# A change to a kernel

A Trainium2 kernel in raw Bass. Each change is traced through the code before it is run; then its result is given, and at the end why.

## The inputs

From the reference program:

~~~python
kernel_name = 'mk_gps_d2_gnn_r8_18c931'
~~~

The reference program's inputs, by name, type and shape:

~~~text
x: float32 [6250, 256]
src: int32 [100000]
dst: int32 [100000]
edge_weight: float32 [100000]
L0_gnn_W_l: float32 [256, 256]
L0_gnn_b_l: float32 [256]
L0_gnn_W_r: float32 [256, 256]
L0_gnn_b_r: float32 [256]
L0_gnn_att: float32 [8, 32]
L0_gnn_bias: float32 [256]
L0_mix_Wq: float32 [256, 256]
L0_mix_bq: float32 [256]
L0_mix_Wk: float32 [256, 256]
L0_mix_bk: float32 [256]
L0_mix_Wv: float32 [256, 256]
L0_mix_bv: float32 [256]
L0_mix_Wfc: float32 [256, 256]
L0_mix_bfc: float32 [256]
L0_ffn_Wg: float32 [256, 8]
L0_ffn_bg: float32 [8]
L0_ffn_W1: float32 [8, 256, 512]
L0_ffn_b1: float32 [8, 512]
L0_ffn_W2: float32 [8, 512, 256]
L0_ffn_b2: float32 [8, 256]
L1_gnn_W1: float32 [256, 64]
L1_gnn_b1: float32 [64]
L1_gnn_W2: float32 [64, 256]
L1_gnn_b2: float32 [256]
L1_mix_w_qkv: float32 [256, 768]
L1_mix_b_qkv: float32 [768]
L1_mix_kln_g: float32 [32]
L1_mix_kln_b: float32 [32]
L1_mix_vln_g: float32 [32]
L1_mix_vln_b: float32 [32]
L1_mix_w1: float32 [256, 256]
L1_mix_b1: float32 [256]
L1_mix_w2: float32 [256, 256]
L1_mix_b2: float32 [256]
L1_ffn_gate_w: float32 [256, 8]
L1_ffn_gate_b: float32 [8]
L1_ffn_w1: float32 [8, 256, 1024]
L1_ffn_b1: float32 [8, 1024]
L1_ffn_w2: float32 [8, 1024, 256]
L1_ffn_b2: float32 [8, 256]
~~~

## The kernel

This version passes the check below. Parts that the changes do not touch are left out, as marked.

~~~python
from contextlib import ExitStack
import numpy as np
import concourse.bass as bass
from concourse import mybir
ALU = mybir.AluOpType
ACT = mybir.ActivationFunctionType
AX = mybir.AxisListType
F32 = mybir.dt.float32
BF16 = mybir.dt.bfloat16
I32 = mybir.dt.int32
U32 = mybir.dt.uint32
P = 128
N = 6250
D = 256
# ... lines 15 to 17 left out
KC = D // P
NB = (N + P - 1) // P
LAST = N - (NB - 1) * P
# ... lines 21 to 38 left out
EPS = 1e-5
SLOPE = 0.2
IN_RANGE = "the tables are made on the chip, every entry is a count bounded by the shapes"
MH = 64
NE = 8
# ... lines 44 to 46 left out
F1 = 1024
CAP = -(-5 * N // (4 * NE))
CT = (CAP + P - 1) // P
FMAX = 3.4028234e38
RW = 2 * D + 2
# ... lines 52 to 56 left out
        self.eng, self.sem, self.base, self.n, self.first = eng, sem, 0, 0, 0
    def did(self, ins):
        ins.then_inc(self.sem, 1)
        self.n += 1
    def sync(self):
        self.eng.wait_ge(self.sem, self.base + self.n)
# ... lines 63 to 65 left out
        self.base, self.n = self.first + k * self.per, 0
    def end(self, steps):
        assert self.n == self.per, (self.n, self.per)
        self.base, self.n = self.first + steps * self.per, 0
# ... lines 70 to 77 left out
    last = min(n for _, _, n in stages) // unroll
# ... lines 79 to 89 left out
def at_least(k, n):
    return not isinstance(k, int) or k >= n
class Chip:
    pass
def end_stage(nc, m):
    nc.clear_and_free_semaphores(m.live)
    m.live.clear()
    nc.all_engine_barrier()
def edge_steps(nc, m, a):
    with ExitStack() as ctx:
        def sb(name, shape, dt=F32):
            return ctx.enter_context(nc.sbuf_tensor("es_" + name, shape, dt))
# ... lines 102 to 111 left out
        ones = sb("ones", [1, P])
# ... lines 113 to 134 left out
        bank = [ps(f"bank{i}") for i in range(4)]
# ... lines 136 to 142 left out
        turned, turnedback, chain = m.sem("es_turned"), m.sem("es_turnedback"), m.sem("es_chain")
# ... lines 144 to 348 left out
    def sb(name, shape):
        return ctx.enter_context(nc.sbuf_tensor("pn_" + name, shape, F32))
# ... lines 351 to 364 left out
        def sb(name, shape, dt=F32):
            return ctx.enter_context(nc.sbuf_tensor("pn_" + name, shape, dt))
# ... lines 367 to 369 left out
        st = m.st
# ... lines 371 to 375 left out
        xt = sb("xt", [P, 2, D])
        xls = sb("xls", [P, 2, LW])
        bank = [ctx.enter_context(nc.psum_tensor(f"pn_bank{i}", [P, 512], F32)) for i in range(8)]
# ... lines 379 to 439 left out
                def normalise(k, u, r):
                    if at_least(k, 2):
                        dve.wait_ge(s["gram_made"], k - 1)
                    xk = x[:, k, :] if isinstance(k, int) else x[:, bass.ds(k, 1), :].rearrange("p a d -> p (a d)")
                    nc.vector.tensor_scalar(xn[:, u, 0:D], xk, m.mean[:, bass.ds(k, 1)], m.rstd[:, bass.ds(k, 1)],
                                            ALU.subtract, ALU.mult).then_inc(s["xn_ready"], 1)
# ... lines 446 to 459 left out
            def _(act):
                finish_stats(None, act, 1, nc, m, st, None, s["var"], s["std"])
                def evacuate(k, u, r):
                    act.wait_ge(s["xt_made"], k + 1)
                    if at_least(k, 2):
                        act.wait_ge(s["xr_made"], k - 1)
                        act.wait_ge(xt_stored[u], 16 * r)
                    nc.scalar.copy(xt[:, u, :], xt_ps[u][:, 0:D]).then_inc(s["xt_ready"], 1)
                pipeline(act, NB, 2, (0, evacuate))
# ... lines 469 to 481 left out
                def turn(k, u, r):
                    pe.wait_ge(s["xn_ready"], k + 1)
                    if at_least(k, 2):
                        pe.wait_ge(s["xt_ready"], k - 1)
                    for q in range(KC):
                        last = nc.tensor.transpose(xt_ps[u][:, q * P:(q + 1) * P], xn[:, u, q * P:(q + 1) * P], m.ident[:, :])
                    last.then_inc(s["xt_made"], 1)
# ... lines 489 to 508 left out
        def sb(name, shape, dt=F32):
            return ctx.enter_context(nc.sbuf_tensor("se_" + name, shape, dt))
        def ps(name, shape, dt=F32):
# ... lines 512 to 516 left out
        dlb, place = sb("dlb", [P, 2, GS * P], BF16), sb("place", [P, 1])
# ... lines 518 to 527 left out
        table = m.xl_d.rearrange("b p d -> (b p) d")
# ... lines 529 to 631 left out
def normalise_edges(nc, m, a):
    with ExitStack() as ctx:
        def sb(name, shape, dt=F32):
            return ctx.enter_context(nc.sbuf_tensor("ne_" + name, shape, dt))
# ... lines 636 to 639 left out
        bank = [ctx.enter_context(nc.psum_tensor(f"ne_bank{i}", [P, 512], F32)) for i in range(4)]
# ... lines 641 to 649 left out
            def _(pool):
                nc.gpsimd.memset(blank[:, :, 0:RW - 1], 0.0).then_inc(s["blank"], 1)
                nc.gpsimd.memset(blank[:, :, RW - 1:RW], 1.0e6).then_inc(s["blank"], 1)
# ... lines 653 to 741 left out
            def _(act):
                act.wait_ge(s["w"], 1)
                nc.scalar.activation(lnw[:, :], lnw[:, :], ACT.Ln).then_inc(s["ln"], 1)
                for q in range(4):
                    act.wait_ge(s["exps"], q + 1)
                    o = slice(q * CL // 4, (q + 1) * CL // 4)
                    nc.scalar.activation(al[:, o], al[:, o], ACT.Exp).then_inc(s["exped"], 1)
# ... lines 749 to 772 left out
def aggregate_edges(nc, m, a):
    with ExitStack() as ctx:
        def sb(name, shape, dt=F32):
            return ctx.enter_context(nc.sbuf_tensor("ae_" + name, shape, dt))
        v = sb("v", [P, 4, GS, AW])
        oh = sb("oh", [P, 2, GS, P])
        bank = [ctx.enter_context(nc.psum_tensor(f"ae_bank{i}", [P, 512], F32)) for i in range(8)]
        acc = m.big1[:, 0:NB * AW].rearrange("p (b d) -> p b d", d=AW)
        m.acc = acc
# ... lines 782 to 784 left out
        LOW = 1
# ... lines 786 to 818 left out
            def _(pool):
                def scale_high(g, w, r):
                    pool.wait_ge(landed[w], 32 * (r + 1))
                    x, ex = scaled(w, g, LOW, GS)
                    nc.gpsimd.tensor_tensor(x, x, ex, ALU.mult).then_inc(s["high_ready"], 1)
                pipeline(pool, NG, U, (0, scale_high))
# ... lines 825 to 864 left out
def of_block(t, k):
    return t[:, bass.ds(k, 1), :].rearrange("p a d -> p (a d)")
def expert_weights0(nc, m, ctx):
    FC = F0 // P
# ... lines 869 to 873 left out
    m.b2_0 = ctx.enter_context(nc.sbuf_tensor("b2_0", [P, NE, D], F32))
# ... lines 875 to 885 left out
def finish_attention(nc, m, a):
    with ExitStack() as ctx:
        def sb(name, shape, dt=F32):
            return ctx.enter_context(nc.sbuf_tensor("fa_" + name, shape, dt))
# ... lines 890 to 898 left out
        xs, xt = sb("xs", [P, 4, D]), sb("xt", [P, 4, D])
        xb, ga = sb("xb", [P, 2, D]), sb("ga", [P, 2, D])
        bank = [ctx.enter_context(nc.psum_tensor(f"fa_bank{i}", [P, 512], F32)) for i in range(6)]
# ... lines 902 to 990 left out
                def finish(k, u, r):
                    dve.wait_ge(s["gb_ready"], k + 1)
                    dve.wait_ge(s["mixed"], k + 1)
                    V.tensor_tensor(m.acc[:, bass.ds(k, 1), 0:D].rearrange("p a d -> p (a d)"), ga[:, u % 2, :], bank[u % 2][:, 0:D],
                                    ALU.add).then_inc(s["res_ready"], 1)
                def stats(k, u, r):
                    dve.wait_ge(s["res_ready"], k + 1)
                    V.bn_stats(of_block(m.st, k), m.acc[:, bass.ds(k, 1), 0:D].rearrange("p a d -> p (a d)")).then_inc(s["stat"], 1)
                pipeline(dve, NB, 4, (2, stats), (1, finish), (0, combine), (0, add))
            @block.scalar
            def _(act):
                act.wait_ge(s["sqrt_in"], 1)
                nc.scalar.activation(m.tmp1[:, :], m.tmp0[:, :], ACT.Sqrt).then_inc(s["sqrt"], 1)
# ... lines 1004 to 1047 left out
    e8 = m.e8[:, :].unsqueeze(1).to_broadcast([P, NB, NE])
# ... lines 1049 to 1058 left out
def route(nc, m, a, layer):
    with ExitStack() as ctx:
        def sb(name, shape, dt=F32):
            return ctx.enter_context(nc.sbuf_tensor(f"r{layer}_" + name, shape, dt))
        wg, bg = sb("wg", [P, KC, NE]), sb("bg", [P, NE])
        xn, xt = sb("xn", [P, 4, D]), sb("xt", [P, 4, D])
        score = sb("score", [P, NB, NE])
        mask1, mask2, both = sb("mask1", [P, NB, NE]), sb("mask2", [P, NB, NE]), sb("both", [P, NB, NE])
        tot, incl, notfirst = sb("tot", [P, NE, NB]), sb("incl", [P, NE, NB]), m.notfirst
        cand = m.w[:, 0:NB * NE].rearrange("p (b e) -> p b e", e=NE)
        slot = m.w[:, NB * NE:2 * NB * NE].rearrange("p (b e) -> p b e", e=NE)
        valid, best, tri = sb("valid", [P, NB]), sb("best", [P, NB]), sb("tri", [P, P])
        base, tiles, tint = sb("base", [P, NE]), sb("tiles", [P, NE]), sb("tint", [P, NE], I32)
        sf = sb("sf", [P, 2, NB])
        disp = sb("disp", [P, 2, 7, TW if layer == 0 else RW])
        first = sb("first", [P, NB])
        token = sb("token", [P, NB])
        didx = sb("didx", [P, 2, 2, 7], U32)
        bank = [ctx.enter_context(nc.psum_tensor(f"r{layer}_bank{i}", [P, 512], F32)) for i in range(8)]
        s = {n: m.sem(f"r{layer}_" + n) for n in ("weights masks var std xn_ready xt_made xt_ready g_made g_back counted "
                                                  "totals chain l_in exped slots d_ready r_ready t_ready indexed issued sent0 sent1 experts res_out").split()}
        sent = [s["sent0"], s["sent1"]]
        buf = (m.buf0_d, m.buf1_d)[layer]
        res = m.acc
        pairs = 2 - layer
        def rows_of(k):
            return res[:, bass.ds(k, 1), 0:D].rearrange("p a d -> p (a d)")
# ... lines 1086 to 1142 left out
                def normalise(k, u, r):
                    if at_least(k, 4):
                        dve.wait_ge(s["xt_made"], k - 3)
                    V.tensor_scalar(xn[:, u, :], rows_of(k), m.mean[:, bass.ds(k, 1)], m.rstd[:, bass.ds(k, 1)],
                                    ALU.subtract, ALU.mult).then_inc(s["xn_ready"], 1)
                def gate(k, u, r):
                    dve.wait_ge(s["g_made"], k + 1)
                    V.tensor_tensor(of_block(score, k), bank[4 + u % 2][:, 0:NE], bg[:, :], ALU.add).then_inc(s["g_back"], 1)
# ... lines 1151 to 1172 left out
                    V.tensor_tensor(both[:, :, :], mask1[:, :, :], mask2[:, :, :], ALU.add).then_inc(s["counted"], 1)
                else:
                    V.tensor_copy(both[:, :, :], mask1[:, :, :]).then_inc(s["counted"], 1)
# ... lines 1176 to 1241 left out
                            V.tensor_copy(disp[:, v // 7, :, at], what[:, bass.ds(g * 7, 7)]).then_inc(s["t_ready"], 1)
# ... lines 1243 to 1254 left out
                def evacuate(k, u, r):
                    act.wait_ge(s["xt_made"], k + 1)
                    if at_least(k, 4):
                        act.wait_ge(s["g_made"], k - 3)
                    nc.scalar.copy(xt[:, u, :], bank[u][:, 0:D]).then_inc(s["xt_ready"], 1)
# ... lines 1260 to 1263 left out
                    def residual(k, v, r):
                        if v % 7 == 0 and at_least(k, 14):
                            act.wait_ge(sent[v // 7], 16 * 7 * r)
                        nc.scalar.copy(disp[:, v // 7, v % 7, D:2 * D], rows_of(k)).then_inc(s["r_ready"], 1)
# ... lines 1268 to 1271 left out
                def turn(k, u, r):
                    pe.wait_ge(s["xn_ready"], k + 1)
                    if at_least(k, 4):
                        pe.wait_ge(s["xt_ready"], k - 3)
                    for q in range(KC):
                        last = nc.tensor.transpose(bank[u][:, q * P:(q + 1) * P], xn[:, u, q * P:(q + 1) * P], m.ident[:, :])
                    last.then_inc(s["xt_made"], 1)
# ... lines 1279 to 1292 left out
                nc.tensor.matmul(bank[7][:, 0:NB * NE], m.ones[:, :], flat, start=True, stop=True).then_inc(s["totals"], 1)
def experts0(nc, m, a):
    with ExitStack() as ctx:
        def sb(name, shape, dt=F32):
            return ctx.enter_context(nc.sbuf_tensor("e0_" + name, shape, dt))
        FC = F0 // P
        w1, b1, w2, b2 = m.w1_0, m.b1_0, m.w2_0, m.b2_0
        xs, xt = sb("xs", [P, 2, TW]), sb("xt", [P, 2, D])
        which, idx = sb("which", [P, T0]), sb("idx", [P, T0], U32)
        hb, hg, ht = sb("hb", [P, F0]), sb("hg", [P, F0]), sb("ht", [P, 2, F0])
        y = sb("y", [P, 2, D])
        bank = [ctx.enter_context(nc.psum_tensor(f"e0_bank{i}", [P, 512], F32)) for i in range(8)]
# ... lines 1305 to 1308 left out
        with nc.Block() as block:
            @block.sync
            def _(sp):
                def load(j, u, r):
                    if at_least(j, 2):
                        sp.wait_ge(s["xt_made"], j - 1)
                        sp.wait_ge(s["indexed"], j - 1)
                    sp.dma_start(xs[:, u, :], m.buf0_d[bass.ds(j * P, P), :]).then_inc(x_in[u], 16)
                pipeline(sp, T0, 2, (0, load))
            @block.vector
            def _(dve):
# ... lines 1320 to 1335 left out
                def turned(j, u, r):
                    dve.wait_ge(s["ht_made"], j + 1)
                    if at_least(j, 2):
                        dve.wait_ge(s["y_made"], j - 1)
                    V.tensor_copy(ht[:, u, :], ht_ps[u][:, :]).then_inc(s["ht_ready"], 1)
# ... lines 1341 to 1351 left out
            def _(pool):
                for j in range(T0):
# ... lines 1354 to 1356 left out
                    nc.gpsimd.indirect_dma_start(m.y0_d, bass.IndirectOffsetOnAxis(ap=idx[:, j:j + 1], axis=0), y[:, j % 2, :], None,
                                                 bounds_check=2 * NP - 1, oob_is_err=False).then_inc(y_out[j % 2], 16)
# ... lines 1359 to 1361 left out
            def _(act):
                def evacuate(j, u, r):
                    act.wait_ge(s["xt_made"], j + 1)
                    if at_least(j, 2):
                        act.wait_ge(s["h_made"], j - 1)
                    nc.scalar.copy(xt[:, u, :], xt_ps[u][:, 0:D]).then_inc(s["xt_ready"], 1)
# ... lines 1368 to 1374 left out
            def _(pe):
                def turn(j, u, r):
                    pe.wait_ge(x_in[u], 16 * (r + 1))
                    if at_least(j, 2):
                        pe.wait_ge(s["xt_ready"], j - 1)
                    for c in range(KC):
                        last = nc.tensor.transpose(xt_ps[u][:, c * P:(c + 1) * P], xs[:, u, c * P:(c + 1) * P], m.ident[:, :])
                    last.then_inc(s["xt_made"], 1)
# ... lines 1383 to 1414 left out
def combine_and_project(nc, m, a):
    with ExitStack() as ctx:
        def sb(name, shape, dt=F32):
            return ctx.enter_context(nc.sbuf_tensor("cp_" + name, shape, dt))
        G = 7
        NGR = NB // G
        y = sb("y", [P, 2, 2, G, D])
        w1 = sb("w1", [P, KC, MH])
        xn, xt = sb("xn", [P, G, D]), sb("xt", [P, G, D])
        bank = [ctx.enter_context(nc.psum_tensor(f"cp_bank{i}", [P, 512], F32)) for i in range(6)]
# ... lines 1425 to 1429 left out
        with nc.Block() as block:
# ... lines 1431 to 1449 left out
            def _(dve):
# ... lines 1451 to 1453 left out
                def combine(g, u, r):
                    dve.wait_ge(y_in[u], 32 * (r + 1))
                    c.at(g)
                    y0, res = y[:, u, 0, :, :], m.acc[:, bass.ds(g * G, G), 0:D]
# ... lines 1458 to 1465 left out
                    st = m.st[:, bass.ds(g * G, G), :]
                    mean, rstd, tmp0, tmp1 = (group(t, g) for t in (m.mean, m.rstd, m.tmp0, m.tmp1))
# ... lines 1468 to 1476 left out
                    V.tensor_scalar(tmp0, tmp0, 1.0 / D, EPS, ALU.mult, ALU.add).then_inc(s["var"], 1)
# ... lines 1478 to 1486 left out
                def scale(g, u, r):
                    for i in range(G):
                        k = g * G + i
                        dve.wait_ge(s["h_made"], k + 1)
                        V.tensor_scalar(of_block(m.table, k), bank[4 + i % 2][:, 0:MH], m.dinv[:, bass.ds(k, 1)], None,
                                        ALU.mult).then_inc(s["t_ready"], 1)
                pipeline(dve, NGR, 2, (0, combine), (0, scale))
            @block.scalar
            def _(act):
                def finish(g, u, r):
# ... lines 1497 to 1508 left out
            def _(pe):
                def turn(g, i):
# ... lines 1511 to 1517 left out
                def project(g, i):
# ... lines 1519 to 1536 left out
def convolve(nc, m, a, which):
    with ExitStack() as ctx:
        def sb(name, shape, dt=F32):
            return ctx.enter_context(nc.sbuf_tensor(f"v{which}_" + name, shape, dt))
# ... lines 1541 to 1543 left out
        xt = sb("xt", [P, D])
        bank = [ctx.enter_context(nc.psum_tensor(f"v{which}_bank{i}", [P, 512], F32)) for i in range(8)]
        s = {n: m.sem(f"v{which}_" + n) for n in "in0 in1 tiles_in oh_ready summed added started xt_in weights".split()}
        landed = [s["in0"], s["in1"]]
        iota = bank[3 + which][:, 0:P]
        table = m.t_d.rearrange("b p n -> (b p) n")
        if which == 0:
# ... lines 1551 to 1553 left out
            var, std, rstd = sb("var", [P, 2, H]), sb("std", [P, 2, H]), sb("rstd", [P, 2, H])
# ... lines 1555 to 1559 left out
        else:
            w2, b2 = sb("w2", [P, KC, D]), sb("b2", [P, D])
            ht, xb = sb("ht", [P, KC, P]), sb("xb", [P, D])
            wqt, w1 = sb("wqt", [P, KC, D]), sb("w1", [P, KC, D])
            bq, b1 = sb("bq", [P, KC]), sb("b1", [P, KC])
# ... lines 1565 to 1571 left out
        with nc.Block() as block:
# ... lines 1573 to 1624 left out
            def _(dve):
# ... lines 1626 to 1655 left out
                def variance(k, u, r):
                    dve.wait_ge(s["squared"], k + 1)
                    V.tensor_reduce(var[:, :, :], sq[:, :, :, :], AX.X, ALU.add).then_inc(s["summed16"], 1)
                    dve.wait_ge(s["summed16"], k + 1)
                    if at_least(k, 1):
                        dve.wait_ge(s["std_ready"], k)
                    V.tensor_scalar(var[:, :, :], var[:, :, :], 1.0 / HC, EPS, ALU.mult, ALU.add).then_inc(s["var_ready"], 1)
                def scale(k, u, r):
# ... lines 1664 to 1669 left out
                    wide = rstd[:, :, :].unsqueeze(3).to_broadcast([P, 2, H, HC])
# ... lines 1671 to 1682 left out
                def normalise(k, u, r):
# ... lines 1684 to 1689 left out
                def finish(k, u, r):
# ... lines 1691 to 1694 left out
                    res = of_block(m.acc, k)[:, 0:D]
                    V.tensor_tensor(res, res, xb[:, :], ALU.add).then_inc(s["res_ready"], 1)
                def refresh():
                    dve.wait_ge(s["added"], NS)
                    part = lambda t, c: t[:, 7 * c:7 * c + 7, :]
                    dinv = lambda c: m.dinv[:, 7 * c:7 * c + 7].unsqueeze(2).to_broadcast([P, 7, MH])
# ... lines 1701 to 1712 left out
                def fold():
                    c = Chain(dve, s["chain"])
                    wide = lambda row: row[:, :].unsqueeze(1).to_broadcast([P, P // HC, HC])
# ... lines 1716 to 1745 left out
            def _(act):
# ... lines 1747 to 1763 left out
                if which == 0:
                    pipeline(act, NB, 1, (1, root), (0, square))
                    act.wait_ge(s["kv_used"], NB)
                    for q in range(KC):
                        nc.scalar.copy(m.gram[:, q, 0:P + 1], bank[4 + q][:, 0:P + 1]).then_inc(s["sums_out"], 1)
                        nc.scalar.copy(m.gram[:, q, P + 1:2 * P + 1], bank[6 + q][:, 0:P]).then_inc(s["sums_out"], 1)
# ... lines 1770 to 1774 left out
            def _(pe):
                def total(g, u):
# ... lines 1777 to 1780 left out
                    at = slots_of(nc, m, mybir.EngineType.PE, g * GS, GS)
# ... lines 1782 to 1786 left out
                def project(k, u, r):
# ... lines 1788 to 1824 left out
                else:
# ... lines 1826 to 1833 left out
                                             start=(h == 0), stop=(h == KC - 1))
                    for q in range(KC):
                        for h in range(KC):
                            last = nc.tensor.matmul(bank[7][:, q:q + 1], kvw[:, h, q * P:(q + 1) * P], bq[:, h:h + 1],
                                                    start=(h == 0), stop=(h == KC - 1))
                    last.then_inc(s["m2_made"], 1)
# ... lines 1840 to 1900 stand in the diff
    eng.dma_start(w2[:, u, :, :], a["L1_ffn_w2"][bass.ds(e, 1)].rearrange("a (f p) d -> p (a f) d", p=P)).then_inc(loaded, 16)
def experts1(nc, m, a):
    with ExitStack() as ctx:
        def sb(name, shape, dt=F32):
            return ctx.enter_context(nc.sbuf_tensor("e1_" + name, shape, dt))
        FC, UT = F1 // P, CT // 2
        UR = UT * P
        used = (UR, CAP - UR)
        NU = 2 * NE
# ... lines 1910 to 1916 stand in the diff
        consts, bad = sb("consts", [P, 3]), sb("bad", [P, 3, UT, D], mybir.dt.uint8)
        bank = [ctx.enter_context(nc.psum_tensor(f"e1_bank{i}", [P, 512], F32)) for i in range(8)]
        xt_ps, h_ps, y_ps = bank[0:2], bank[2:5], bank[5:8]
        s = {n: m.sem("e1_" + n) for n in ("biases w0 w1 x0 x1 x2 x3 y0 y1 xt_made xt_ready h_made h_ready down "
                                           "y_made y_ready indexed finished issued chain").split()}
        w_in, y_out = [s["w0"], s["w1"]], [s["y0"], s["y1"]]
        x_in = [s[f"x{u}"] for u in range(4)]
        with nc.Block() as block:
            @block.sync
            def _(sp):
                sp.dma_start(b1[:, :, :], a["L1_ffn_b1"].rearrange("e (f p) -> p e f", p=P), allow_slow_non_contiguous=True)\
                    .then_inc(s["biases"], 16)
                sp.dma_start(b2[:, :, :].rearrange("p e f -> p (e f)"), a["L1_ffn_b2"].rearrange("e f -> (e f)").partition_broadcast(P))\
                    .then_inc(s["biases"], 16)
                def load(j, v, r):
                    if at_least(j, 4):
                        sp.wait_ge(s["finished"], j - 3)
                    sp.dma_start(xs[v], m.buf1_d[bass.ds(j * UR, UR), :].rearrange("(t p) d -> p t d", p=P)).then_inc(x_in[v], 16)
# ... lines 1935 to 1940 left out
            def _(pool):
                def scatter(j, v, r):
# ... lines 1943 to 1947 left out
                    for t in range(UT):
                        nc.gpsimd.indirect_dma_start(m.out, bass.IndirectOffsetOnAxis(ap=idx[:, u, t:t + 1], axis=0),
                                                     y[:, u, t, :], None, bounds_check=N - 1, oob_is_err=False).then_inc(y_out[u], 16)
                pipeline(pool, NU, 4, (0, scatter))
                for u in range(2):
                    pool.wait_ge(y_out[u], 16 * UT * NU // 2)
            @block.vector
            def _(dve):
                V = nc.vector
                def turned(j, v, r):
                    dve.wait_ge(s["xt_made"], j + 1)
# ... lines 1959 to 1964 left out
                    for q in range(KC):
                        V.tensor_copy(xt[:, q, :], xt_ps[q][:, :]).then_inc(s["xt_ready"], 1)
                def finish(j, v, r):
                    e, u = 2 * r + v // 2, v % 2
                    if at_least(j, 2):
                        dve.wait_ge(y_out[u], 16 * UT * (2 * r + v // 2))
                    for t in range(UT):
                        dve.wait_ge(s["y_made"], UT * j + t + 1)
                        V.tensor_tensor(y[:, u, t, :], y_ps[(UT * v + t) % 2][:, 0:D], of_block(b2, e), ALU.add).then_inc(s["y_ready"], 1)
                    V.tensor_copy(idx[:, u, :], xs[v][:, :, RW - 1]).then_inc(s["indexed"], 1)
                    dve.wait_ge(s["y_ready"], UT * (j + 1))
# ... lines 1976 to 2007 left out
            def _(pe):
                def turn(j, v, r):
                    pe.wait_ge(x_in[v], 16 * (r + 1))
                    if at_least(j, 1):
                        pe.wait_ge(s["xt_ready"], KC * j)
# ... lines 2013 to 2015 left out
                    last.then_inc(s["xt_made"], 1)
                def up(j, v, r):
# ... lines 2018 to 2020 left out
                    pe.wait_ge(s["xt_ready"], KC * (j + 1))
# ... lines 2022 to 2028 left out
                def down(j, v, r):
                    u = v // 2
                    pe.wait_ge(s["h_ready"], FC * (j + 1))
                    for t in range(UT):
                        if t >= 2 or at_least(j, 1):
                            pe.wait_ge(s["y_ready"], UT * j + t - 1)
# ... lines 2035 to 2038 left out
                    nc.tensor.transpose(xt_ps[0][0:1, 0:P], m.ident[:, 0:1], m.ident[:, :]).then_inc(s["down"], 1)
                pipeline(pe, NU, 4, (1, up), (0, turn), (1, down))
def memory(nc, ctx):
    m = Chip()
    def sb(name, shape, dt=F32):
        return ctx.enter_context(nc.sbuf_tensor(name, shape, dt))
    def dram(name, shape, dt=F32):
        return nc.dram_tensor(name, shape, dt).ap()
    m.live = []
    def sem(name):
        m.live.append(nc.alloc_semaphore(name=name))
        return m.live[-1]
    m.sem = sem
# ... lines 2052 to 2055 left out
    m.ident, m.iota, m.ones = sb("ident", [P, P]), sb("iota", [P, P]), sb("ones", [P, P])
# ... lines 2057 to 2065 left out
    m.buf1_d = dram("buf1_d", [NE * CT * P, RW])
    m.dinv, m.prob, m.st, m.e8 = sb("dinv", [P, NB]), sb("prob", [P, NB]), sb("st", [P, NB, 6]), sb("e8", [P, NE])
    m.slots, m.erow, m.etab = sb("slots", [P, 2, NB], U32), sb("erow", [P, T0]), sb("etab", [1, T0], I32)
    m.xj_d = dram("xj_d", [2 * NG, P, GS // 2 * LW])
    m.ex = sb("ex", [P, NS * H])
    m.mean, m.rstd = sb("mean", [P, NB]), sb("rstd", [P, NB])
    m.tmp0, m.tmp1 = sb("tmp0", [P, NB]), sb("tmp1", [P, NB])
    m.kvt, m.bd = sb("kvt", [P, KC, P]), sb("bd", [P, KC, P])
    gram = sb("gram", [P, KC * (D + 1)])
    m.gram = gram[:, :].rearrange("p (c n) -> p c n", c=KC)
    m.notfirst = gram[:, 0:NE * NB].rearrange("p (e b) -> p e b", e=NE)
# ... lines 2077 to 2084 stand in the diff
        m = memory(nc, ctx)
        m.out = out
        with ExitStack() as proj:
            projection_weights(nc, m, proj)
            edge_steps(nc, m, a)
            end_stage(nc, m)
            project_nodes(nc, m, a)
            end_stage(nc, m)
        for stage in (score_edges, normalise_edges, aggregate_edges, finish_attention):
            stage(nc, m, a)
            end_stage(nc, m)
        with ExitStack() as ffn:
            expert_weights0(nc, m, ffn)
            route(nc, m, a, 0)
            end_stage(nc, m)
            experts0(nc, m, a)
            end_stage(nc, m)
        combine_and_project(nc, m, a)
        end_stage(nc, m)
# ... lines 2104 to 2112 stand in the diff
def laid_out(inputs):
    arrays = {n: np.ascontiguousarray(v) for n, v in inputs.items() if n not in ("L0_mix_Wk", "L0_mix_Wv", "L0_mix_Wfc")}
    for name, turned in TURNED.items():
        arrays[turned] = np.ascontiguousarray(np.asarray(inputs[name]).T)
    qkv = np.asarray(inputs["L1_mix_w_qkv"]).reshape(D, H, 3 * HC)
    arrays["WqT1"] = np.ascontiguousarray(qkv[:, :, 0:HC].reshape(D, D).T)
    return arrays
def kernel(**inputs):
# ... lines 2121 to 2124 left out
    a = {n: nc.dram_tensor("in_" + n, v.shape, mybir.dt.from_np(v.dtype), kind="ExternalInput").ap() for n, v in arrays.items()}
# ... lines 2126 to 2129 left out
~~~

## The check

Each version is built for the chip and then run in the instruction-level simulator with its race detector on. The run must end, and the outputs must be finite and agree with the reference within bounds. A version can fail by a data race, a semaphore race, a deadlock, NaN or inf, wrong values, a read of memory that it has not written, or a refusal by the build. The simulator fills memory that was never written with NaN and refuses most reads of bytes that still belong to an earlier tile. The race detector takes semaphore waits and drains, with what follows from them, as order. Queue order serves between TensorE's matmuls and transposes, except in the row-tile case below; on another engine it does not order a compute instruction's write after an earlier compute instruction's read, whatever the distance. It also counts as data races, when nothing orders them, two engines on one PSUM bank and 32-partition quadrant, reads included; two matmuls from different row tiles of one tiling mode into one bank and quadrant; and two Pool instructions in which different Q7 cores both read or both write the same 16 partitions, the cores being counted from each operand's start partition. A wait on an engine's compute instruction covers its earlier compute instructions. Most reads of SBUF or PSUM bytes last written under another tensor's name are refused, padding included.

## Change 1, to the kernel above

~~~diff
--- before.py
+++ after.py
@@ -1840,61 +1840,279 @@
                     pe.wait_ge(s["folded"], 2)
                     pe.wait_ge(s["weights"], 32)
                     pipeline(pe, NR, 1, even, (1, down, NB), (0, up, NB), odd)
-def finish_convolution(nc, m, a):
+def finish_and_route1(nc, m, a):
     with ExitStack() as ctx:
         def sb(name, shape, dt=F32):
-            return ctx.enter_context(nc.sbuf_tensor("fc_" + name, shape, dt))
+            return ctx.enter_context(nc.sbuf_tensor("fr_" + name, shape, dt))
+        G = 7
+        NGR = NB // G
         w2, ut, us = sb("w2", [MH + 1, D]), sb("ut", [MH + 1, 4, P]), sb("us", [P, 4, MH])
-        bank = [ctx.enter_context(nc.psum_tensor(f"fc_bank{i}", [P, 512], F32)) for i in range(6)]
-        s = {n: m.sem("fc_" + n) for n in "weights ones u_ready ut_made ut_ready made res_ready stat".split()}
+        wg, bg = sb("wg", [P, KC, NE]), sb("bg", [P, NE])
+        xt, disp = sb("xt", [P, 4, D]), sb("disp", [P, 2, G, RW])
+        score, mask, cand, gap = (sb(n, [P, G, NE]) for n in ("score", "mask", "cand", "gap"))
+        best, least, sf = sb("best", [P, G]), sb("least", [P, G]), sb("sf", [P, G])
+        tot, incl = sb("tot", [P, NE, G]), sb("incl", [P, 2, NE, G])
+        notfirst, start, limit = sb("notfirst", [P, NE, G]), sb("start", [P, NE]), sb("limit", [P, NE])
+        valid, token, tri = sb("valid", [P, NB]), sb("token", [P, NB]), sb("tri", [P, P])
+        bank = [ctx.enter_context(nc.psum_tensor(f"fr_bank{i}", [P, 512], F32)) for i in range(8)]
+        s = {n: m.sem("fr_" + n) for n in ("weights masks ones u_ready ut_made ut_ready made res_ready stat chain var std xn_ready "
+                                           "xt_made xt_ready g_made g_back l_in exped counted totals t_ready r_ready slots "
+                                           "sent0 sent1 experts res_out").split()}
+        sent = [s["sent0"], s["sent1"]]
+        def rows_of(k):
+            return m.acc[:, k, 0:D]
+        def gates(g):
+            return bank[6][:, 64 * (g % 2):64 * (g % 2) + G * NE].rearrange("p (b e) -> p b e", e=NE)
+        def ranks(g):
+            return bank[7][:, 128 * (g % 2):128 * (g % 2) + G * NE]
+        def totals(g):
+            return bank[7][:, 128 * (g % 2) + 64:128 * (g % 2) + 64 + G * NE]
         with nc.Block() as block:
             @block.sync
             def _(sp):
                 sp.dma_start(w2[0:MH, :], a["L1_gnn_W2"]).then_inc(s["weights"], 16)
                 sp.dma_start(w2[MH:MH + 1, :], a["L1_gnn_b2"].rearrange("(a n) -> a n", a=1)).then_inc(s["weights"], 16)
+                sp.dma_start(wg[:, :, :], a["L1_ffn_gate_w"].rearrange("(c p) n -> p c n", p=P)).then_inc(s["weights"], 16)
+                sp.dma_start(bg[:, :], a["L1_ffn_gate_b"].partition_broadcast(P)).then_inc(s["weights"], 16)
+                for g in range(NGR):
+                    b0, b1 = G * g, min(G * g + G, NB - 1)
+                    sp.wait_ge(s["res_ready"], G * (g + 1))
+                    sp.dma_start(m.out[b0 * P:b1 * P, :].rearrange("(b p) d -> p b d", p=P), m.acc[:, b0:b1, 0:D]).then_inc(s["res_out"], 16)
+                sp.dma_start(m.out[(NB - 1) * P:N, :], m.acc[0:LAST, NB - 1, 0:D]).then_inc(s["res_out"], 16)
+                sp.wait_ge(s["res_out"], 16 * (NGR + 1))
+            @block.gpsimd
+            def _(pool):
+                nc.gpsimd.memset(tri[:, :], 1.0).then_inc(s["masks"], 1)
+                nc.gpsimd.memset(valid[:, :], 1.0).then_inc(s["masks"], 1)
+                nc.gpsimd.memset(notfirst[:, :, :], 1.0).then_inc(s["masks"], 1)
+                nc.gpsimd.iota(m.e8[:, :], [[1, NE]], base=-NE, channel_multiplier=0,
+                               allow_small_or_imprecise_dtypes=True).then_inc(s["masks"], 1)
+                nc.gpsimd.iota(token[:, :], [[P, NB]], base=0, channel_multiplier=1,
+                               allow_small_or_imprecise_dtypes=True).then_inc(s["masks"], 1)
+                nc.gpsimd.iota(start[:, :], [[CT * P, NE]], base=0, channel_multiplier=0,
+                               allow_small_or_imprecise_dtypes=True).then_inc(s["masks"], 1)
+                nc.gpsimd.iota(limit[:, :], [[CT * P, NE]], base=CAP, channel_multiplier=0,
+                               allow_small_or_imprecise_dtypes=True).then_inc(s["masks"], 1)
+                pool.wait_ge(s["masks"], 7)
+                nc.gpsimd.affine_select(out=tri[:, :], in_=tri[:, :], compare_op=ALU.is_ge, fill=0.0, base=-1,
+                                        pattern=[[1, P]], channel_multiplier=-1).then_inc(s["masks"], 1)
+                nc.gpsimd.affine_select(out=valid[:, :], in_=valid[:, :], compare_op=ALU.is_ge, fill=0.0, base=N - 1,
+                                        pattern=[[-P, NB]], channel_multiplier=-1).then_inc(s["masks"], 1)
+                nc.gpsimd.affine_select(out=notfirst[:, :, :], in_=notfirst[:, :, :], compare_op=ALU.is_ge, fill=0.0, base=-1,
+                                        pattern=[[0, NE], [1, G]], channel_multiplier=0).then_inc(s["masks"], 1)
+                for g in range(NGR):
+                    pool.wait_ge(s["r_ready"], G * (g + 1))
+                    pool.wait_ge(s["t_ready"], 2 * (g + 1))
+                    pool.wait_ge(s["slots"], g + 1)
+                    for i in range(G):
+                        k = G * g + i
+                        nc.gpsimd.indirect_dma_start(m.buf1_d, bass.IndirectOffsetOnAxis(ap=m.slots[:, 0, k:k + 1], axis=0),
+                                                     disp[:, g % 2, i, :], None, bounds_check=m.buf1_d.shape[0] - 1,
+                                                     oob_is_err=False).then_inc(sent[g % 2], 16)
+                for u in range(2):
+                    pool.wait_ge(sent[u], 16 * G * ((NGR + 1 - u) // 2))
             @block.vector
             def _(dve):
+                c = Chain(dve, s["chain"])
                 V = nc.vector
                 V.memset(ut[MH:MH + 1, :, :], 1.0).then_inc(s["ones"], 1)
-                def scale(k, u, r):
-                    if at_least(k, 4):
+                def scale(k):
+                    if k >= 4:
                         dve.wait_ge(s["ut_made"], k - 3)
-                    V.tensor_scalar(us[:, u, :], of_block(m.agg, k), m.dinv[:, bass.ds(k, 1)], None, ALU.mult).then_inc(s["u_ready"], 1)
-                def finish(k, u, r):
+                    V.tensor_scalar(us[:, k % 4, :], m.agg[:, k, :], m.dinv[:, k:k + 1], None, ALU.mult).then_inc(s["u_ready"], 1)
+                def finish(k):
                     dve.wait_ge(s["made"], k + 1)
-                    res = of_block(m.acc, k)[:, 0:D]
-                    V.scalar_tensor_tensor(res, bank[4 + u % 2][:, 0:D], 0.0, res, ALU.max, ALU.add).then_inc(s["res_ready"], 1)
-                def stats(k, u, r):
+                    V.scalar_tensor_tensor(rows_of(k), bank[2 + k % 2][:, 0:D], 0.0, rows_of(k), ALU.max, ALU.add).then_inc(s["res_ready"], 1)
+                def stats(k):
                     dve.wait_ge(s["res_ready"], k + 1)
-                    V.bn_stats(of_block(m.st, k), of_block(m.acc, k)[:, 0:D]).then_inc(s["stat"], 1)
-                pipeline(dve, NB, 4, (0, scale), (5, finish), (6, stats))
+                    V.bn_stats(m.st[:, k, :], rows_of(k)).then_inc(s["stat"], 1)
+                def variance(g):
+                    part = slice(G * g, G * g + G)
+                    st, mean, tmp0, tmp1 = m.st[:, part, :], m.mean[:, part], m.tmp0[:, part], m.tmp1[:, part]
+                    dve.wait_ge(s["stat"], G * (g + 1))
+                    c.did(V.tensor_tensor(tmp0, st[:, :, 1], st[:, :, 4], ALU.subtract))
+                    c.did(V.tensor_tensor(tmp1, st[:, :, 2], st[:, :, 5], ALU.add))
+                    c.did(V.tensor_tensor(mean, st[:, :, 1], st[:, :, 4], ALU.add))
+                    c.sync()
+                    c.did(V.tensor_tensor(tmp0, tmp0, tmp0, ALU.mult))
+                    c.did(V.tensor_scalar(mean, mean, 0.5, None, ALU.mult))
+                    c.sync()
+                    c.did(V.scalar_tensor_tensor(tmp0, tmp0, D / 4.0, tmp1, ALU.mult, ALU.add))
+                    c.sync()
+                    V.tensor_scalar(tmp0, tmp0, 1.0 / D, EPS, ALU.mult, ALU.add).then_inc(s["var"], 1)
+                def normalise(g):
+                    part = slice(G * g, G * g + G)
+                    dve.wait_ge(s["std"], g + 1)
+                    c.did(V.reciprocal(m.rstd[:, part], m.tmp1[:, part]))
+                    if g >= 2:
+                        dve.wait_ge(sent[g % 2], 16 * G * (g // 2))
+                    V.tensor_copy(disp[:, g % 2, :, RW - 1], token[:, part]).then_inc(s["t_ready"], 1)
+                    c.sync()
+                    for i in range(G):
+                        k = G * g + i
+                        V.tensor_scalar(disp[:, g % 2, i, 0:D], rows_of(k), m.mean[:, k:k + 1], m.rstd[:, k:k + 1],
+                                        ALU.subtract, ALU.mult).then_inc(s["xn_ready"], 1)
+                def choose(g):
+                    part = slice(G * g, G * g + G)
+                    wide = lambda t: t[:, :].unsqueeze(2).to_broadcast([P, G, NE])
+                    e8 = m.e8[:, :].unsqueeze(1).to_broadcast([P, G, NE])
+                    dve.wait_ge(s["g_made"], G * (g + 1))
+                    V.tensor_tensor(score[:, :, :], gates(g), bg[:, :].unsqueeze(1).to_broadcast([P, G, NE]), ALU.add).then_inc(s["g_back"], 1)
+                    dve.wait_ge(s["g_back"], g + 1)
+                    c.did(V.tensor_reduce(best[:, :], score[:, :, :], AX.X, ALU.max))
+                    c.sync()
+                    c.did(V.tensor_tensor(cand[:, :, :], score[:, :, :], wide(best), ALU.is_equal))
+                    V.tensor_tensor(gap[:, :, :], score[:, :, :], wide(best), ALU.subtract).then_inc(s["l_in"], 1)
+                    c.sync()
+                    c.did(V.tensor_tensor(cand[:, :, :], cand[:, :, :], e8, ALU.mult))
+                    c.sync()
+                    c.did(V.tensor_reduce(least[:, :], cand[:, :, :], AX.X, ALU.min))
+                    c.sync()
+                    c.did(V.tensor_tensor(mask[:, :, :], e8, wide(least), ALU.is_equal))
+                    c.sync()
+                    V.tensor_tensor(mask[:, :, :], mask[:, :, :], valid[:, part].unsqueeze(2).to_broadcast([P, G, NE]), ALU.mult)\
+                        .then_inc(s["counted"], 1)
+                def place(g):
+                    part = slice(G * g, G * g + G)
+                    now = incl[:, g % 2, :, :]
+                    flat = lambda t: t.rearrange("p e b -> p (e b)")
+                    over, slot = score, cand
+                    dve.wait_ge(s["totals"], g + 1)
+                    c.did(V.tensor_copy(tot[:, :, :], totals(g).rearrange("p (b e) -> p e b", e=NE)))
+                    c.sync()
+                    c.did(V.tensor_tensor(tot[:, :, 0], tot[:, :, 0], start[:, :] if g == 0 else incl[:, (g - 1) % 2, :, G - 1], ALU.add))
+                    c.sync()
+                    c.did(V.tensor_tensor_scan(flat(now), flat(notfirst[:, :, :]), flat(tot[:, :, :]), 0.0, ALU.mult, ALU.add))
+                    c.sync()
+                    c.did(V.tensor_tensor(slot[:, :, :], now.rearrange("p e b -> p b e"), totals(g).rearrange("p (b e) -> p b e", e=NE), ALU.subtract))
+                    c.sync()
+                    c.did(V.tensor_tensor(slot[:, :, :], slot[:, :, :], ranks(g).rearrange("p (b e) -> p b e", e=NE), ALU.add))
+                    c.sync()
+                    c.did(V.tensor_tensor(over[:, :, :], slot[:, :, :], limit[:, :].unsqueeze(1).to_broadcast([P, G, NE]), ALU.is_ge))
+                    c.sync()
+                    c.did(V.scalar_tensor_tensor(slot[:, :, :], over[:, :, :], 1.0e6, slot[:, :, :], ALU.mult, ALU.add))
+                    c.sync()
+                    c.did(V.tensor_tensor(slot[:, :, :], mask[:, :, :], slot[:, :, :], ALU.mult))
+                    c.sync()
+                    c.did(V.tensor_reduce(sf[:, :], slot[:, :, :], AX.X, ALU.add))
+                    dve.wait_ge(s["exped"], g + 1)
+                    c.did(V.tensor_reduce(best[:, :], gap[:, :, :], AX.X, ALU.add))
+                    c.sync()
+                    c.did(V.reciprocal(m.prob[:, part], best[:, :]))
+                    V.scalar_tensor_tensor(m.slots[:, 0, part], valid[:, part], -1.0e6, sf[:, :], ALU.mult, ALU.add).then_inc(s["slots"], 1)
+                    c.sync()
+                    V.tensor_copy(disp[:, g % 2, :, RW - 2], m.prob[:, part]).then_inc(s["t_ready"], 1)
+                for k in range(5):
+                    scale(k)
+                dve.wait_ge(s["masks"], 10)
+                for g in range(NGR + 1):
+                    if g < NGR:
+                        for k in range(G * g, G * g + G):
+                            if k + 5 < NB:
+                                scale(k + 5)
+                            finish(k)
+                            if k > G * g:
+                                stats(k - 1)
+                        stats(G * g + G - 1)
+                        variance(g)
+                    if g >= 1:
+                        choose(g - 1)
+                    if g < NGR:
+                        normalise(g)
+                    if g >= 1:
+                        place(g - 1)
             @block.scalar
             def _(act):
-                def evacuate(k, u, r):
+                for e in range(2):
+                    load_expert_weights1(act, m, a, e, e, s["experts"])
+                def turned(k):
                     act.wait_ge(s["ut_made"], k + 1)
-                    if at_least(k, 4):
+                    if k >= 4:
                         act.wait_ge(s["made"], k - 3)
-                    nc.scalar.copy(ut[0:MH, u, :], bank[u][0:MH, 0:P]).then_inc(s["ut_ready"], 1)
-                pipeline(act, NB, 4, (0, evacuate))
+                    nc.scalar.copy(ut[0:MH, k % 4, :], bank[k % 2][0:MH, 0:P]).then_inc(s["ut_ready"], 1)
+                def normal_turned(k):
+                    act.wait_ge(s["xt_made"], k + 1)
+                    if k >= 4:
+                        act.wait_ge(s["g_made"], k - 3)
+                    nc.scalar.copy(xt[:, k % 4, :], bank[4 + k % 2][:, 0:D]).then_inc(s["xt_ready"], 1)
+                def residual(k):
+                    g = k // G
+                    if g >= 2 and k % G == 0:
+                        act.wait_ge(sent[g % 2], 16 * G * (g // 2))
+                    act.wait_ge(s["res_ready"], k + 1)
+                    nc.scalar.copy(disp[:, g % 2, k % G, D:2 * D], rows_of(k)).then_inc(s["r_ready"], 1)
+                for k in range(4):
+                    turned(k)
+                for g in range(NGR + 1):
+                    for k in range(G * g, G * g + G):
+                        if k + 4 < NB:
+                            turned(k + 4)
+                        if g >= 1:
+                            normal_turned(k - G)
+                            residual(k - G)
+                    if g < NGR:
+                        act.wait_ge(s["var"], g + 1)
+                        nc.scalar.activation(m.tmp1[:, G * g:G * g + G], m.tmp0[:, G * g:G * g + G], ACT.Sqrt).then_inc(s["std"], 1)
+                    if g >= 1:
+                        act.wait_ge(s["l_in"], g)
+                        nc.scalar.activation(gap[:, :, :], gap[:, :, :], ACT.Exp).then_inc(s["exped"], 1)
+                act.wait_ge(s["experts"], 64)
             @block.tensor
             def _(pe):
-                def turn(k, u, r):
-                    if at_least(k, 4):
-                        pe.wait_ge(s["ut_ready"], k - 3)
+                def turn(k):
                     pe.wait_ge(s["u_ready"], k + 1)
-                    nc.tensor.matmul(bank[u][0:MH, 0:P], us[:, u, :], m.ident[:, :], start=True, stop=True).then_inc(s["ut_made"], 1)
-                def project(k, u, r):
+                    if k >= 2:
+                        pe.wait_ge(s["ut_ready"], k - 1)
+                    nc.tensor.matmul(bank[k % 2][0:MH, 0:P], us[:, k % 4, :], m.ident[:, :], start=True, stop=True).then_inc(s["ut_made"], 1)
+                def project(k):
                     pe.wait_ge(s["ut_ready"], k + 1)
-                    if at_least(k, 2):
+                    if k >= 2:
                         pe.wait_ge(s["res_ready"], k - 1)
-                    nc.tensor.matmul(bank[4 + u % 2][:, 0:D], ut[:, u, :], w2[:, :], start=True, stop=True).then_inc(s["made"], 1)
-                pe.wait_ge(s["weights"], 32)
+                    nc.tensor.matmul(bank[2 + k % 2][:, 0:D], ut[:, k % 4, :], w2[:, :], start=True, stop=True).then_inc(s["made"], 1)
+                def turn_normal(k):
+                    pe.wait_ge(s["xn_ready"], k + 1)
+                    if k >= 2:
+                        pe.wait_ge(s["xt_ready"], k - 1)
+                    for q in range(KC):
+                        last = nc.tensor.transpose(bank[4 + k % 2][:, q * P:(q + 1) * P],
+                                                   disp[:, k // G % 2, k % G, q * P:(q + 1) * P], m.ident[:, :])
+                    last.then_inc(s["xt_made"], 1)
+                def gate(k):
+                    g, i = k // G, k % G
+                    pe.wait_ge(s["xt_ready"], k + 1)
+                    if i == 0 and g >= 2:
+                        pe.wait_ge(s["g_back"], g - 1)
+                    for q in range(KC):
+                        last = nc.tensor.matmul(gates(g)[:, i, :], xt[:, k % 4, q * P:(q + 1) * P], wg[:, q, :],
+                                                start=(q == 0), stop=(q == KC - 1))
+                    last.then_inc(s["g_made"], 1)
+                pe.wait_ge(s["weights"], 64)
                 pe.wait_ge(s["ones"], 1)
-                pipeline(pe, NB, 4, (0, turn), (3, project))
+                for k in range(4):
+                    turn(k)
+                project(0)
+                for g in range(NGR + 1):
+                    for k in range(G * g, G * g + G):
+                        if k + 4 < NB:
+                            turn(k + 4)
+                        if k + 1 < NB:
+                            project(k + 1)
+                        if g >= 1:
+                            turn_normal(k - G)
+                            if k > G * g:
+                                gate(k - G - 1)
+                    if g >= 1:
+                        gate(G * g - 1)
+                        pe.wait_ge(s["counted"], g)
+                        if g >= 3:
+                            pe.wait_ge(s["slots"], g - 2)
+                        flat = mask[:, :, :].rearrange("p b e -> p (b e)")
+                        nc.tensor.matmul(ranks(g - 1), tri[:, :], flat, start=True, stop=True)
+                        nc.tensor.matmul(totals(g - 1), m.ones[:, :], flat, start=True, stop=True).then_inc(s["totals"], 1)
 def weights1(m):
-    W = KC * F1
-    return (m.big0[:, 0:2 * W].rearrange("p (u c f) -> p u c f", u=2, c=KC),
-            m.big0[:, 2 * W:4 * W].rearrange("p (u f d) -> p u f d", u=2, d=D))
+    W, at = KC * F1, NB * MH
+    return (m.big0[:, at:at + 2 * W].rearrange("p (u c f) -> p u c f", u=2, c=KC),
+            m.big0[:, at + 2 * W:at + 4 * W].rearrange("p (u f d) -> p u f d", u=2, d=D))
 def load_expert_weights1(eng, m, a, u, e, loaded):
     w1, w2 = weights1(m)
     eng.dma_start(w1[:, u, :, :], a["L1_ffn_w1"][bass.ds(e, 1)].rearrange("a (c p) f -> p (a c) f", p=P)).then_inc(loaded, 16)
@@ -1910,7 +2128,7 @@
         w1, w2 = weights1(m)
         b1, b2 = sb("b1", [P, NE, FC]), sb("b2", [P, NE, D])
         b1e = sb("b1e", [P, 2, FC])
-        room = [m.ex[:, i * UT * RW:(i + 1) * UT * RW] for i in range(3)] + [m.big0[:, 4 * KC * F1:4 * KC * F1 + UT * RW]]
+        room = [m.ex[:, i * UT * RW:(i + 1) * UT * RW] for i in range(3)] + [m.big0[:, 0:UT * RW]]
         xs, xt = [one.rearrange("p (t d) -> p t d", d=RW) for one in room], sb("xt", [P, KC, UR])
         ht, y = sb("ht", [P, FC, UR]), sb("y", [P, 2, UT, D])
         idx = sb("idx", [P, 2, UT], U32)
@@ -2077,8 +2295,8 @@
     m.t_d = dram("t_d", [NB, P, MH])
     m.m2, m.c2 = sb("m2", [P, KC, D]), sb("c2", [P, KC])
     m.big0, m.big1 = sb("big0", [P, 2 * CL]), sb("big1", [P, 2 * CL + 8])
-    m.table = m.big0[:, 0:NB * MH].rearrange("p (b n) -> p b n", n=MH)
-    m.agg = m.big0[:, NB * MH:2 * NB * MH].rearrange("p (b n) -> p b n", n=MH)
+    m.agg = m.big0[:, 0:NB * MH].rearrange("p (b n) -> p b n", n=MH)
+    m.table = m.big0[:, NB * MH:2 * NB * MH].rearrange("p (b n) -> p b n", n=MH)
     return m
 def build(nc, a, out):
     with ExitStack() as ctx:
@@ -2104,9 +2322,7 @@
         for which in range(2):
             convolve(nc, m, a, which)
             end_stage(nc, m)
-        finish_convolution(nc, m, a)
-        end_stage(nc, m)
-        route(nc, m, a, 1)
+        finish_and_route1(nc, m, a)
         end_stage(nc, m)
         experts1(nc, m, a)
 TURNED = {"L0_gnn_W_l": "W_lT", "L0_gnn_W_r": "W_rT", "L0_mix_Wk": "WkT", "L0_mix_Wv": "WvT", "L0_mix_Wfc": "WfcT"}
~~~

### Trace

1. The hunks in order.
 - `finish_convolution` becomes `finish_and_route1`. It takes 8 banks (0-1 turn, 2-3 project, 4-5 normal transpose, 6 `gates`, 7 `ranks` and `totals`), the two-slot `disp`, and new semaphores, among them `t_ready`, `slots`, `r_ready` and `sent0/1`.
 - `weights1` shifts by `NB * MH` inside `big0`.
 - In `experts1`, `room[3]` moves to `big0[:, 0:UT*RW]`.
 - In `memory`, `agg` and `table` swap halves of `big0`.
 - In `build`, `finish_convolution` and `route(…, 1)` are replaced by the one stage.

 Constants: NB=49, LAST=106, G=7, NGR=7, KC=2, CAP=977, CT=8, RW=514.

2. Does `big0` hold the shifted weights? at=3136 and W=2048, so the end is 3136+8192=11328 floats. `big0` has 2*CL. `big1` has 2*CL+8 and holds `acc` of NB*AW floats, of which each row gives 0:256, so 2*CL+8 ≥ 12544. It fits. The weights start at 3136, past `agg` (0:3136), which `scale` still reads, and they cover `table`, which this stage does not read. `room[3]` spans 0:2056, below the weights, and is used in the next stage. The scalar queue loads two experts with two DMAs each, 64 in all, and `act.wait_ge(s["experts"], 64)` agrees.

3. Banks 0-3. `turn(k)` waits `ut_ready >= k-1`, so the copy of k-2 out of `bank[k%2]` is done. `project(k)` waits `res_ready >= k-1`, so `finish(k-2)` is done. `us` slot k%4 is rewritten after `ut_made >= k-3`, and `ut` slot k%4 after `made >= k-3`. All closed.

4. Bank 6: can `gate` of group g write while `choose(g-1)` reads? The last gate of group g-1 is followed by `pe.wait_ge(s["counted"], g)`. `counted` comes after the `score` addition in `choose(g-1)`. Closed.
 Bank 7: the matmuls of group g wait `counted >= g+1`. `choose(g)` comes after `place(g-1)` on VectorE, and a wait covers earlier instructions. Closed. These are single matmuls with `start=True`. Each gate group finishes before the next one opens, so clearing the bank's bits does no harm, as the Trainium skill describes under PSUM.

5. Progress.
 - First trips: PE does turn 0..3, needing `u_ready` 4 and `ut_ready` 2. ACT `turned(0..3)` has no `made` wait. `scale(4)` needs `ut_made` 1.
 - Middle, k=13: `scale(18)` needs `ut_made` 15, given at PE's k=10. `finish(13)` needs `made` 14, given at k=12.
 - End of trip g=1: PE waits `counted` 1. VectorE reaches `choose(0)` after `variance(1)` and needs `g_made` 7, which PE gave just before.
 - ACT takes `var` 2, then Sqrt, then `l_in` 1, which suits `normalise(1)` followed by `place(0)`.
 - At g=7 no new blocks are finished, `choose(6)` and `place(6)` run, and `sent` ends at 16*7*4 and 16*7*3.

 No cycle appears.

6. Which increments satisfy Pool's wait before the scatter? Pool waits `r_ready >= G*(g+1)`, `t_ready >= 2*(g+1)` and `slots >= g+1`. `t_ready` is raised once in `normalise(g)` (the token column RW-1) and once at the end of `place(g)` (the probability column RW-2). The VectorE loop body is `choose(g-1)`, `normalise(g)`, `place(g-1)`. The increments therefore run:
 - `normalise(0)`: 1
 - `normalise(1)`: 2
 - `place(0)`: 3
 - `normalise(2)`: 4
 - `place(1)`: 5

 The value 2 that Pool wants for g=0 is already reached by `normalise(1)`, before `place(0)` begins.

7. Does `slots` cover the missing part? In `place(0)` the order is: `V.scalar_tensor_tensor(m.slots[:, 0, part], …).then_inc(s["slots"], 1)`, then `c.sync()`, then `V.tensor_copy(disp[:, g % 2, :, RW - 2], m.prob[:, part]).then_inc(s["t_ready"], 1)`. The slots increment precedes the copy. `r_ready` comes from ACT's `residual` and says nothing about column RW-2. So once `slots` is 1, Pool is free to issue DMAs that read `disp[:, 0, i, :]`, all 514 columns, while VectorE has yet to write column 512. Nothing orders the pair.

8. Other trips. When `slots` reaches g+1 in `place(g)`, `t_ready` is (g+2) from `normalise` plus g from earlier `place` calls, 2g+2, exactly the wait. The same hole stands for g=0..5. For g=6 there is no `normalise(7)`, so the value is 7+6=13, and 14 needs the final copy. That trip is ordered.

9. Is this a semaphore race instead? All `t_ready` increments come from VectorE in one order and the threshold is always met by the same one, so the wait is deterministic but too weak. The conflict is in memory: a DMA read of SBUF against a VectorE write.

10. Reuse of `disp`. `normalise(g)` for g≥2 and `residual` both wait `sent[g%2] >= 16*7*(g//2)`, which is 112 for g=2 and all seven scatters of group 0. That side is sound. `mask` is rewritten by `choose(g+1)` after `place(g)` waited `totals`. `gap` is guarded by `exped`. Both close.

11. Slot values. `valid` is 1 for real rows. `start` has `base=0` and `limit` has `base=CAP`, so `sf` for a kept token is e*1024 + position, below 8192. The write is `valid * -1.0e6 + sf`, with no +1e6 anywhere in the printed chain. The sum is about -1e6 for kept tokens and 0 for invalid rows, while overflowed ones land in range. Rows would then be dropped or misplaced in `buf1_d`. This is a second fault. Its effect comes with the scatters.

12. Operands. The `slot` operations read only one PSUM tensor each, with `now`/`slot` in SBUF. Pool touches no PSUM. The stage's largest tensor, `disp`, has the size `route` already used for layer 1. Nothing here points to a refusal.

13. Weighing. The unordered pair on `disp[:, 0, :, RW-2]` is met at the first scatter of group 0, since the detector goes by order and no wait supplies it. An early DMA could also fetch the unwritten column, but that is the same race seen through timing. The slot arithmetic would spoil values later. The forecast is a data race between the Pool scatter's read of `disp` and VectorE's copy of the probabilities.

Verdict before the run: it fails with a data race (chance of passing: 3 in 100).

### Result

The version failed with a data race.

~~~text
RaceCondition: Single-core race (core 0)
READ(fr_disp) without proper synchronization with prior op WRITE(fr_disp) which is DVE instruction #6366, but this READ is only synchronized with DVE instructions through #6365. The current op is SDMA packets on SWDGE queue 0 (qPoolDynamic) engines 0,1,2,3,4,5,6,7,8,9,10,11,12,13,14,15 (#2621 on engine 0).
Prior Instruction I-22816 : DVE TensorCopy wait:S[fr_chain]>=30 out=[dt.float32@fr_disp_set+512:[[7196, 128], [514, 7]]] in=[dt.float32@prob_set:[[49, 128], [1, 7]]]  update:S[fr_t_ready]++1
Current Instruction I-22474 :  PL DMACopy out=[dt.float32@buf1_d_set:[[514, 8192], [1, 514]]] in=[dt.float32@fr_disp_set:[[7196, 128], [1, 514]], dt.uint32@slots_set:[[98, 128], [1, 1]], R[Pool_val_8191_22472]] queue=qPoolDynamic mode=Copy oob_is_err=False cce_op=AluOpType.bypass single_packet=False ant_dge_precooked=False  update:S[fr_sent0]+=16
~~~

## Trying a fix

Step 7's fault: #6366 is VectorE's copy into column 512, #6365 the `slots` write beneath Pool's wait; the first scatter (`fr_sent0`) reads both. `slots` must be raised last. Step 11's slot fault is mended too: the missing 1e6 goes into `sf`.

~~~diff
--- before.py
+++ after.py
@@ -2000,7 +2000,8 @@
                     c.sync()
                     c.did(V.reciprocal(m.prob[:, part], best[:, :]))
+                    c.did(V.tensor_scalar(sf[:, :], sf[:, :], 1.0e6, None, ALU.add))
+                    c.sync()
+                    V.tensor_copy(disp[:, g % 2, :, RW - 2], m.prob[:, part]).then_inc(s["t_ready"], 1)
                     V.scalar_tensor_tensor(m.slots[:, 0, part], valid[:, part], -1.0e6, sf[:, :], ALU.mult, ALU.add).then_inc(s["slots"], 1)
-                    c.sync()
-                    V.tensor_copy(disp[:, g % 2, :, RW - 2], m.prob[:, part]).then_inc(s["t_ready"], 1)
                 for k in range(5):
                     scale(k)
~~~

Pool's wait on `slots` now covers the earlier probability copy, in every group. The added instruction is counted by `c.did` and synced before `sf` is read. Kept tokens get their row, invalid and overflowed rows about 1e6, beyond the bounds check; these sums are exact in fp32. PE's wait on `slots` only comes later and closes no cycle. The remaining risk is a further fault in `experts1` or in left-out lines, so passing is likely but not certain. Chance of passing: 80 in 100.

The patched version passed the check.

The pass confirms that the two edits together satisfy the check; neither was run alone, and the patched version was not run on a chip. The moved `slots` write cures the race, which stood in groups 0 to 5 (group 6 was already ordered), and keeps the pipeline; PE's `slots` wait covers one more copy. "`slots` must be raised last" is too strong: waiting for `t_ready` at 2g+3, or 14 for the last group, would also order the pair.

## Why change 1 failed

The deciding rule comes from the code: a count shared by two producers proves only the increments that must have come by then. The Trainium skill's architecture page calls unsynced concurrent access to the same memory a real hazard. Before the change, `route` ran as its own stage; the waits that ordered its dispatch likely stand in left-out lines.

The slot fault has its own rule, also from the code: the large constants added to a slot must come to 0 for a kept row and carry a padding or overflowed row past `bounds_check`.

On a chip the scatter could carry an unwritten or older probability into `buf1_d`. The gap is short, so harm is possible rather than certain (not run).

The trace in hindsight. The forecast was right. Step 6 decided it, by counting `t_ready` through the shifted order, and step 7 added that `slots` comes before the copy. One statement is false: step 11 says that there is no +1e6 anywhere in the printed chain, but `place` adds 1.0e6 to the slots at or over the limit through `V.scalar_tensor_tensor(slot[:, :, :], over[:, :, :], 1.0e6, slot[:, :, :], ALU.mult, ALU.add)`. That term is why overflowed rows land in range after `valid * -1.0e6`, as the same step goes on to say; what is missing is a further +1e6 for every row. The forecast did not rest on it.

Step 8's claim for groups 1 to 5, and its ordered last group, follow from the code but were not run separately. Step 11's second fault stands in the failing code, where `valid * -1.0e6` shifts the kept tokens. The failing run stopped at the race, so the fault's effect on values is not run; the patched version adds 1.0e6 to `sf` first. Its pass supports the progress and bank arguments of steps 3 to 5 in the simulator.

To carry over. When a pipelined rewrite lets one semaphore count two producers from different stages, list its increments in issue order and check which of them meets each threshold; a consumer that needs both can take a threshold that cannot be met without both, a count from each, or a wait on a compute instruction that comes after both on their engine.
